# A change to a kernel

A Trainium2 kernel in raw Bass. Each change is traced through the code before it is run; then its result is given, and at the end why.

## The inputs

From the reference program:

~~~python
kernel_name = 'mk_decoder_postln_d1_seqx_r8_0e14db'
~~~

The reference program's inputs, by name, type and shape:

~~~text
x: float32 [32, 56, 128]
ctx_1024: float32 [32, 1500, 128]
L0_attn_w_attn: float32 [128, 384]
L0_attn_b_attn: float32 [384]
L0_attn_w_proj: float32 [128, 128]
L0_attn_b_proj: float32 [128]
L0_xattn_wq: float32 [128, 128]
L0_xattn_wk: float32 [128, 128]
L0_xattn_wv: float32 [128, 128]
L0_xattn_wo: float32 [128, 128]
L0_xattn_rel_bias: float32 [32, 16]
L0_ffn_w1_w: float32 [512, 128]
L0_ffn_w1_s: float32 [512]
L0_ffn_w2_w: float32 [512, 128]
L0_ffn_w2_s: float32 [512]
L0_ffn_h1_w: float32 [512, 512]
L0_ffn_h1_s: float32 [512]
L0_ffn_h2_w: float32 [512, 512]
L0_ffn_h2_s: float32 [512]
L0_ffn_w3_w: float32 [128, 512]
L0_ffn_w3_s: float32 [128]
~~~

## The kernel

This version passes the check below. Parts that the changes do not touch are left out, as marked.

~~~python
from contextlib import ExitStack
import numpy as np
import concourse.bass as bass
from concourse import mybir
F32 = mybir.dt.float32
BF16 = mybir.dt.bfloat16
ALU = mybir.AluOpType
ACT = mybir.ActivationFunctionType
AX = mybir.AxisListType
B, T, C, S = 32, 56, 128, 1500
H, DH = 16, 8
HID = 512
P = 128
EPS = 1e-5
TOK = B * T
GB = 8
NG = B // GB
GT = GB * T
TT = 2 * T
NTG = GT // TT
PAIRS = H // 2
SLOTS = 6
KRUNS = (3, 2, 1)
QPART = (0, 0, 0, 1, 1, 2)
ROWS = 2 * SLOTS * DH
C_ROW = ROWS
M_ROW = ROWS + 3
AUG = ROWS + 6
HT = H * T
HALF = HT // 2
ST = -(-S // P)
CH = 500
NCH = S // CH
NEAR = 146
URANGE = NEAR + T - 1
VG = 6
# ... lines 37 to 42 stand in the diff
    pass
def setup_block(nc, d, m):
    with ExitStack() as ctx:
        sem = lambda n: ctx.enter_context(nc.semaphore(n))
        rel = ctx.enter_context(nc.sbuf_tensor("rel", [32, H], F32))
        onehot = ctx.enter_context(nc.sbuf_tensor("onehot", [32, URANGE], F32))
        u_sb = ctx.enter_context(nc.sbuf_tensor("u_sb", [H, URANGE], F32))
        far = ctx.enter_context(nc.sbuf_tensor("far", [1, H], F32))
        c_row = ctx.enter_context(nc.sbuf_tensor("c_row", [1, HT], F32))
        c_rest = ctx.enter_context(nc.sbuf_tensor("c_rest", [1, HT], F32))
        c_parts = ctx.enter_context(nc.sbuf_tensor("c_parts", [1, 3, HT], BF16))
        u_ps = ctx.enter_context(nc.psum_tensor("u_ps", [H, 512], F32))
        t_ps = ctx.enter_context(nc.psum_tensor("t_ps", [P, 2, 512], F32))
        s_load, s_c, s_cd = sem("su_load"), sem("su_c"), sem("su_cd")
        s_mem, s_u, s_ue = sem("su_mem"), sem("su_u"), sem("su_ue")
        s_ud, s_un, s_t, s_te, s_kz = sem("su_ud"), sem("su_un"), sem("su_t"), sem("su_te"), sem("su_kz")
        s_cr = sem("su_cr")
        block = ctx.enter_context(nc.Block())
        @block.sync
        def _(sp):
            sp.dma_start(rel[:, :], d["rel_bias"]).then_inc(s_load, 16)
            sp.dma_start(onehot[:, :], d["onehot"]).then_inc(s_load, 16)
            sp.dma_start(m.ident[:, :], d["ident"]).then_inc(s_load, 16)
            sp.dma_start(far[:, :], d["rel_bias"][31:32, :]).then_inc(s_c, 16)
            sp.wait_ge(s_ue, 1)
            sp.dma_start(d["skew"], u_sb[:, :].unsqueeze(1).broadcast_to([H, T, URANGE])).then_inc(s_ud, 16)
            sp.wait_ge(s_ud, 16)
            flat = d["skew"].rearrange("(p a) t u -> a p (t u)", a=2)
            for a in range(2):
                src = flat[a][:, T - 1:T - 1 + T * (URANGE - 1)].rearrange("p (t u) -> t p u", t=T)
                sp.dma_start(m.near_nat[a * T:(a + 1) * T, :, :], src[:, :, 0:NEAR]).then_inc(s_un, 16)
            sp.wait_ge(s_mem, 1)
            sp.wait_ge(s_cd, 3)
            for r in range(4):
                sp.dma_start(m.qst[C_ROW:C_ROW + 3, r, :, :].rearrange("i p c -> i (p c)"),
# ... lines 78 to 80 left out
        def _(pool):
            areas = [(m.qst[:, :, :, :], 0.0)] + [(m.kst[ROWS:P, r, :, :], 0.0) for r in range(2)]
            areas += [(m.kst[ROWS:AUG, r, :, :], 1.0) for r in range(2)]
            areas += [(m.vals[:, r, :, :], 1.0) for r in range(2)]
            for n, (area, value) in enumerate(areas):
# ... lines 86 to 89 left out
        def _(pe):
# ... lines 91 to 93 left out
            for p in range(PAIRS):
# ... lines 95 to 100 left out
        def _(dve):
# ... lines 102 to 107 left out
            nc.vector.tensor_tensor(c_rest[:, :], c_row[:, :], c_parts[:, 0, :], ALU.subtract).then_inc(s_cr, 1)
# ... lines 109 to 111 left out
            nc.vector.tensor_tensor(c_parts[:, 2, :], c_rest[:, :], c_parts[:, 1, :], ALU.subtract).then_inc(s_cd, 1)
            dve.wait_ge(s_u, 1)
            nc.vector.tensor_copy(u_sb[:, :], u_ps[:, 0:URANGE]).then_inc(s_ue, 1)
            for p in range(PAIRS):
                dve.wait_ge(s_t, p + 1)
                nc.vector.tensor_copy(m.near_t0[:, p * TT:(p + 1) * TT], t_ps[:, 0, 0:TT])
                nc.vector.tensor_copy(m.near_t1[:, p * TT:(p + 1) * TT],
                                      t_ps[0:NEAR - P, 1, 0:TT]).then_inc(s_te, 1)
def self_attention_block(nc, d, m):
    with ExitStack() as ctx:
        sem = lambda n: ctx.enter_context(nc.semaphore("sa_" + n))
        sb = lambda n, sh, dt=F32: ctx.enter_context(nc.sbuf_tensor(n, sh, dt))
# ... lines 124 to 131 left out
        at, res = sb("at", [C, NG, GT]), sb("res", [TT, NG, NTG, C])
# ... lines 133 to 136 left out
        ps = ctx.enter_context(nc.psum_tensor("sa_ps", [P, 8, 512], F32))
        s_ld, s_xn = sem("ld"), sem("xn")
        s_q, s_k, s_v, s_qe, s_ke, s_ve = (sem(n) for n in ("q", "k", "v", "qe", "ke", "ve"))
        s_s, s_sm, s_sub, s_e, s_p = (sem(n) for n in ("s", "sm", "sub", "e", "p"))
        s_pt, s_pte, s_o, s_oe, s_y, s_ye = (sem(n) for n in ("pt", "pte", "o", "oe", "y", "ye"))
        s_var, s_sd, s_x1, s_x1t, s_x1e = (sem(n) for n in ("var", "sd", "x1", "x1t", "x1e"))
        s_qx, s_q1, s_qr, s_q3, s_out, s_ch, s_xb = (sem(n) for n in ("qx", "q1", "qr", "q3", "out", "ch", "xb"))
# ... lines 144 to 147 left out
        def _(sp):
            for dst, src in ((wqkv, d["w_attn"]), (bqk, d["b_qk"]), (wproj, d["w_proj"]),
                             (wq, d["wq"]), (mask, d["mask"])):
                sp.dma_start(dst[:, :], src).then_inc(s_ld, 16)
# ... lines 152 to 160 left out
            sp.wait_ge(s_out, 16 * SLOTS * NG)
        @block.gpsimd
        def _(pool):
# ... lines 164 to 166 left out
            nc.gpsimd.tensor_tensor(xb[:, :, :], xn[:, :, :],
                                    bproj[:, :].unsqueeze(1).broadcast_to([TT, NG * NTG, C]),
                                    ALU.add).then_inc(s_xb, 1)
        @block.tensor
        def _(pe):
            pe.wait_ge(s_ld, NLD)
            for g, st in tau_stages:
                if st == 0:
                    if g:
                        pe.wait_ge(s_qe, g)
                        pe.wait_ge(s_ke, g)
                        pe.wait_ge(s_ve, g)
                    xg = xt[:, g * GT:(g + 1) * GT]
                    nc.tensor.matmul(ps[:, 0, 0:GT], wqkv[:, 0:C], xg, start=True, stop=True).then_inc(s_q, 1)
                    nc.tensor.matmul(ps[:, 1, 0:GT], wqkv[:, C:2 * C], xg, start=True, stop=True).then_inc(s_k, 1)
                    for b in range(GB):
                        mm = nc.tensor.matmul(ps[0:T, 2 + b // 4, (b % 4) * C:(b % 4 + 1) * C],
                                              xt[:, g * GT + b * T:g * GT + (b + 1) * T], wqkv[:, 2 * C:3 * C],
                                              start=True, stop=True)
                    mm.then_inc(s_v, 1)
                if st == 1:
# ... lines 188 to 191 left out
                    for b in range(GB):
                        mm = nc.tensor.matmul(ps[0:T, 4, b * T:(b + 1) * T], qt[:, g, b * T:(b + 1) * T],
                                              kt[:, g, b * T:(b + 1) * T], start=True, stop=True)
                    mm.then_inc(s_s, 1)
                if st == 2:
# ... lines 197 to 199 left out
                    for b in range(GB):
                        mm = nc.tensor.transpose(ps[0:T, 5, b * T:(b + 1) * T], sc[:, g, b, :], m.ident[0:T, 0:T])
                    mm.then_inc(s_pt, 1)
                if st == 3:
                    pe.wait_ge(s_pte, g + 1)
                    pe.wait_ge(s_ve, g + 1)
                    if g:
                        pe.wait_ge(s_oe, g)
                    for b in range(GB):
                        mm = nc.tensor.matmul(ps[:, 6, b * T:(b + 1) * T], v[:, g, b, :],
                                              pt[:, g, b * T:(b + 1) * T], start=True, stop=True)
                    mm.then_inc(s_o, 1)
                if st == 4:
# ... lines 213 to 215 left out
                    for i in range(NTG):
                        mm = nc.tensor.matmul(ps[0:TT, 7, i * C:(i + 1) * C], at[:, g, i * TT:(i + 1) * TT],
                                              wproj[:, :], start=True, stop=True)
                    mm.then_inc(s_y, 1)
                if st == 5:
# ... lines 221 to 224 left out
                    for i in range(NTG):
                        mm = nc.tensor.transpose(ps[:, 5, i * TT:(i + 1) * TT], m.x1[:, g * NTG + i, :],
                                                 m.ident[0:TT, 0:TT])
                    mm.then_inc(s_x1t, 1)
# ... lines 229 to 235 left out
        def _(act):
            act.wait_ge(s_ld, NLD)
            for g, st in tau_stages:
                if st == 0:
                    act.wait_ge(s_q, g + 1)
# ... lines 241 to 244 left out
                if st == 3:
                    act.wait_ge(s_o, g + 1)
                    nc.scalar.copy(at[:, g, :], ps[:, 6, 0:GT]).then_inc(s_oe, 1)
# ... lines 248 to 251 left out
                if st == 5:
                    act.wait_ge(s_x1t, g + 1)
                    nc.scalar.copy(x1t[:, g, :], ps[:, 5, 0:GT]).then_inc(s_x1e, 1)
                if st == 6:
                    act.wait_ge(s_qx, g + 1)
                    nc.scalar.copy(qpart[:, 0, g * GT:(g + 1) * GT], ps[:, 4, 0:GT]).then_inc(s_q1, 1)
        @block.vector
        def _(dve):
            count = [0]
            def link(ins):
                count[0] += 1
                ins.then_inc(s_ch, 1)
                dve.wait_ge(s_ch, count[0])
            dve.wait_ge(s_ld, NLD)
            for g, st in tau_stages:
                scg = sc[:, g, :, :]
                bc = lambda a: a[:, g, :].unsqueeze(2).broadcast_to([T, GB, T])
                if st == 0:
                    dve.wait_ge(s_k, g + 1)
                    nc.vector.tensor_scalar(kt[:, g, :], ps[:, 1, 0:GT], bqk[:, 1:2], None, ALU.add).then_inc(s_ke, 1)
                    dve.wait_ge(s_v, g + 1)
                    nc.vector.tensor_tensor(v[:, g, :, :], ps[0:T, 2:4, :].rearrange("p a (b c) -> p (a b) c", b=4),
                                            bv[:, :].unsqueeze(1).broadcast_to([T, GB, C]), ALU.add).then_inc(s_ve, 1)
                if st == 1:
                    dve.wait_ge(s_s, g + 1)
                    nc.vector.scalar_tensor_tensor(
                        out=scg, in0=ps[0:T, 4, 0:GT].rearrange("p (b s) -> p b s", b=GB), scalar=float(C) ** -0.5,
                        in1=mask[:, :].unsqueeze(1).broadcast_to([T, GB, T]), op0=ALU.mult, op1=ALU.add).then_inc(s_sm, 1)
                    dve.wait_ge(s_sm, g + 1)
                    link(nc.vector.tensor_reduce(smx[:, g, :], scg, AX.X, ALU.max))
                    nc.vector.tensor_tensor(scg, scg, bc(smx), ALU.subtract).then_inc(s_sub, 1)
                if st == 2:
                    dve.wait_ge(s_e, g + 1)
                    link(nc.vector.tensor_reduce(ssum[:, g, :], scg, AX.X, ALU.add))
                    link(nc.vector.reciprocal(srec[:, g, :], ssum[:, g, :]))
                    nc.vector.tensor_tensor(scg, scg, bc(srec), ALU.mult).then_inc(s_p, 1)
                    dve.wait_ge(s_pt, g + 1)
                    nc.vector.tensor_copy(pt[:, g, :], ps[0:T, 5, 0:GT]).then_inc(s_pte, 1)
                if st == 4:
                    dve.wait_ge(s_y, g + 1)
                    dve.wait_ge(s_xb, 2)
                    nc.vector.tensor_tensor(res[:, g, :, :].rearrange("p i c -> p (i c)"), ps[0:TT, 7, :],
                                            xb[:, g * NTG:(g + 1) * NTG, :].rearrange("p i c -> p (i c)"),
                                            ALU.add).then_inc(s_ye, 1)
                    dve.wait_ge(s_ye, g + 1)
                    for i in range(NTG):
                        ins = nc.vector.bn_stats(stats[:, g, i, :], res[:, g, i, :])
                    link(ins)
                    for i in range(NTG):
                        ins = nc.vector.bn_aggr(mv[:, g, i, :], stats[:, g, i, :])
                    ins.then_inc(s_var, 1)
                    dve.wait_ge(s_sd, g + 1)
                    link(nc.vector.reciprocal(rstd[:, g, :], sd[:, g, :]))
                    for i in range(NTG):
                        ins = nc.vector.tensor_scalar(m.x1[:, g * NTG + i, :], res[:, g, i, :], mv[:, g, i, 0:1],
                                                      rstd[:, g, i:i + 1], ALU.subtract, ALU.mult)
                    ins.then_inc(s_x1, 1)
                if st == 6:
                    q = lambda i: qpart[:, i, g * GT:(g + 1) * GT]
                    dve.wait_ge(s_q1, g + 1)
                    nc.vector.tensor_tensor(qrest[:, g, :], ps[:, 4, 0:GT], q(0), ALU.subtract).then_inc(s_qr, 1)
                    dve.wait_ge(s_qr, g + 1)
                    link(nc.vector.tensor_copy(q(1), qrest[:, g, :]))
                    nc.vector.tensor_tensor(q(2), qrest[:, g, :], q(1), ALU.subtract).then_inc(s_q3, 1)
def cross_attention_block(nc, d, m):
    with ExitStack() as ctx:
        sem = lambda n: ctx.enter_context(nc.semaphore("ca_" + n))
# ... lines 319 to 328 stand in the diff
        st_ps = ctx.enter_context(nc.psum_tensor("st_ps", [P, 2, 2, 512], F32))
# ... lines 330 to 390 stand in the diff
                    mm = nc.tensor.matmul(pv_ps[32 * q:32 * q + 32, A_COLS:A_COLS + B_COLS],
                                          m.vals[0:K, u % 2, j, 32 * (4 + g):32 * (5 + g)],
                                          e_sb[0:K, j % 4, off:off + B_COLS],
                                          start=False, stop=(j >= ST - 2), skip_group_check=True)
                mm.then_inc(s_pv, 1)
# ... lines 396 to 499 stand in the diff
                        dve.wait_ge(s_rc, b)
                        nc.vector.tensor_tensor(m.xh[:, :, bass.ds((b - 1) * T, T)],
# ... lines 502 to 537 stand in the diff
                        w = b * ST + j
                        if j < 2:
                            act.wait_ge(s_nb, 2 * b + j + 1)
                        act.wait_ge(s_st, w + 1)
                        wait(act, s_pv, w - 3)
# ... lines 543 to 601 stand in the diff
                        src = d["kparts"][r, a, 0:parts, :, c * CH:(c + 1) * CH]
# ... lines 603 to 643 stand in the diff
    with ExitStack() as ctx:
        sem = lambda n: ctx.enter_context(nc.semaphore("ff_" + n))
        sb = lambda n, sh, dt=F32: ctx.enter_context(nc.sbuf_tensor(n, sh, dt))
        wo = sb("wo", [P, PIECES, C])
        w1, w2, w3 = sb("w1", [C, HID]), sb("w2", [C, HID]), sb("w3", [P, KC, C])
        h1, h2 = sb("h1", [P, KC, HID]), sb("h2", [P, KC, HID])
        scales, s3 = sb("scales", [P, 4, KC]), sb("s3", [TT, C])
        res, x2 = sb("f_res", [TT, NG, NTG, C]), sb("x2", [TT, NG, NTG, C])
        stats, mv = sb("f_stats", [TT, NG, NTG, 6]), sb("f_mv", [TT, NG, NTG, 2])
        sd, rstd, eps = sb("f_sd", [TT, NG, NTG]), sb("f_rstd", [TT, NG, NTG]), sb("f_eps", [TT, 1])
        x2t = sb("x2t", [C, NG, GT])
        gate, ha, hb = sb("gate", [P, 2, GT]), sb("ha", [P, KC, NG, GT]), sb("hb", [P, KC, NG, GT])
        y3, out = sb("y3", [TT, 2, NTG, C]), sb("out_sb", [TT, NG, NTG, C])
        ps = ctx.enter_context(nc.psum_tensor("ff_ps", [P, 8, 512], F32))
        s_ld, s_y, s_ye, s_var, s_sd, s_x2, s_t, s_te = (sem(n) for n in ("ld", "y", "ye", "var", "sd", "x2", "t", "te"))
        s_mm, s_g, s_u, s_h1, s_h2, s_y3, s_y3e = (sem(n) for n in ("mm", "g", "u", "h1", "h2", "y3", "y3e"))
        s_out, s_o, s_ch, s_eps = (sem(n) for n in ("out", "o", "ch", "eps"))
        block = ctx.enter_context(nc.Block())
        NLD = 16 * 11
        RING = 6
        items = [("in", g, o, w) for g in range(NG) for o in range(KC) for w in range(2)]
        items += [("h1", g, o, 0) for g in range(NG) for o in range(KC)]
        items += [("h2", g, o, 0) for g in range(NG) for o in range(KC)]
        number = {it: n for n, it in enumerate(items)}
        def bank(n):
            return 2 + n % RING
        def free(pe, n):
            if n >= RING:
                kind, g, o, w = items[n - RING]
                s = {("in", 0): s_g, ("in", 1): s_u, ("h1", 0): s_h1, ("h2", 0): s_h2}[kind, w]
                pe.wait_ge(s, g * KC + o + 1)
        @block.sync
        def _(sp):
            sp.dma_start(wo[:, :, :], d["wo"]).then_inc(s_ld, 16)
            for dst, src in ((w1, "w1"), (w2, "w2")):
                sp.dma_start(dst[:, :], d[src]).then_inc(s_ld, 16)
            for dst, src in ((w3, "w3"), (h1, "h1"), (h2, "h2")):
                sp.dma_start(dst[:, :, :], d[src].rearrange("(k p) n -> p k n", p=P)).then_inc(s_ld, 16)
# ... lines 682 to 693 left out
        def _(pe):
            pe.wait_ge(s_ld, NLD)
            def project(g):
                if g:
                    pe.wait_ge(s_ye, g)
                for i in range(NTG):
                    t0 = g * GT + i * TT
                    for k in range(PIECES):
                        mm = nc.tensor.matmul(ps[0:TT, 0, i * C:(i + 1) * C], m.xh[:, k, t0:t0 + TT], wo[:, k, :],
                                              start=(k == 0), stop=(k == PIECES - 1))
                mm.then_inc(s_y, 1)
            def transposes(g):
# ... lines 706 to 708 left out
                for i in range(NTG):
                    mm = nc.tensor.transpose(ps[:, 1, i * TT:(i + 1) * TT], x2[:, g, i, :], m.ident[0:TT, 0:TT])
                mm.then_inc(s_t, 1)
            def product(n):
                kind, g, o, w = items[n]
                free(pe, n)
                if kind == "in":
                    pe.wait_ge(s_te, g + 1)
                    mm = nc.tensor.matmul(ps[:, bank(n), 0:GT], (w1, w2)[w][:, o * P:(o + 1) * P], x2t[:, g, :],
                                          start=True, stop=True)
                else:
                    weights, src, s = (h1, ha, s_u) if kind == "h1" else (h2, hb, s_h1)
                    pe.wait_ge(s, (g + 1) * KC)
                    for k in range(KC):
                        mm = nc.tensor.matmul(ps[:, bank(n), 0:GT], weights[:, k, o * P:(o + 1) * P], src[:, k, g, :],
                                              start=(k == 0), stop=(k == KC - 1))
                mm.then_inc(s_mm, 1)
# ... lines 726 to 737 left out
            for g in range(NG):
# ... lines 739 to 741 left out
                for i in range(NTG):
                    for k in range(KC):
                        mm = nc.tensor.matmul(ps[0:TT, g % 2, i * C:(i + 1) * C], ha[:, k, g, i * TT:(i + 1) * TT],
                                              w3[:, k, :], start=(k == 0), stop=(k == KC - 1))
                mm.then_inc(s_y3, 1)
        @block.scalar
        def _(act):
# ... lines 749 to 753 left out
            def transposed(g):
                act.wait_ge(s_t, g + 1)
                nc.scalar.copy(x2t[:, g, :], ps[:, 1, 0:GT]).then_inc(s_te, 1)
            deviation(0)
            transposed(0)
            for g in range(NG):
                if g + 1 < NG:
                    deviation(g + 1)
                for o in range(KC):
# ... lines 763 to 766 left out
                    nc.scalar.activation(gate[:, o % 2, :], ps[:, bank(n), 0:GT], ACT.Silu,
                                         scale=scales[:, 0, o:o + 1]).then_inc(s_g, 1)
                if g + 1 < NG:
                    transposed(g + 1)
            for kind, row, dst, s in (("h1", 2, hb, s_h1), ("h2", 3, ha, s_h2)):
                for g in range(NG):
                    for o in range(KC):
                        n = number[kind, g, o, 0]
                        act.wait_ge(s_mm, n + 1)
                        nc.scalar.activation(dst[:, o, g, :], ps[:, bank(n), 0:GT], ACT.Gelu,
                                             scale=scales[:, row, o:o + 1]).then_inc(s, 1)
# ... lines 778 to 780 left out
        def _(dve):
            count = [0]
            def link(ins):
                count[0] += 1
                ins.then_inc(s_ch, 1)
                dve.wait_ge(s_ch, count[0])
            def norm(g, dst, done, last=0):
                for i in range(NTG):
                    ins = nc.vector.bn_stats(stats[:, g, i, :], res[:, g, i, :])
                link(ins)
                for i in range(NTG):
                    ins = nc.vector.bn_aggr(mv[:, g, i, :], stats[:, g, i, :])
                ins.then_inc(s_var, 1)
                dve.wait_ge(s_sd, last + g + 1)
                link(nc.vector.reciprocal(rstd[:, g, :], sd[:, g, :]))
                for i in range(NTG):
                    ins = nc.vector.tensor_scalar(dst[:, g, i, :], res[:, g, i, :], mv[:, g, i, 0:1],
                                                  rstd[:, g, i:i + 1], ALU.subtract, ALU.mult)
                ins.then_inc(done, 1)
# ... lines 800 to 827 left out
        sb = lambda n, sh, dt=F32: ctx.enter_context(nc.sbuf_tensor(n, sh, dt))
# ... lines 829 to 831 left out
        m.xh = sb("xh", [P, PIECES, TOK])
# ... lines 833 to 875 left out
    x, ctx = np.asarray(x), np.asarray(ctx_1024)
# ... lines 877 to 893 left out
    ins, d = {}, {}
# ... lines 895 to 900 left out
    d["qslots"] = nc.dram_tensor("qslots", (2, SLOTS, C // 2, TOK), BF16, kind="Internal").ap()
    d["kparts"] = nc.dram_tensor("kparts", (2, 2, 3, C // 2, S), BF16, kind="Internal").ap()
# ... lines 903 to 905 left out
~~~

## The check

Each version is built for the chip and then run in the instruction-level simulator with its race detector on. The run must end, and the outputs must be finite and agree with the reference within bounds. A version can fail by a data race, a semaphore race, a deadlock, NaN or inf, wrong values, a read of memory that it has not written, or a refusal by the build. The simulator fills memory that was never written with NaN and refuses most reads of bytes that still belong to an earlier tile.

## Change 1, to the kernel above

~~~diff
--- before.py
+++ after.py
@@ -37,6 +37,7 @@
 A_COLS, B_COLS = 3 * T, 2 * T
 PIECES = 5
 MASKED = -10000000000.0
+LOWEST = -3.0e38
 def st_rows(j):
     return min(P, S - j * P)
 class Shared:
@@ -319,10 +320,11 @@
         sb = lambda n, sh, dt=F32: ctx.enter_context(nc.sbuf_tensor(n, sh, dt))
         wk, wv = sb("wk", [C, C]), sb("wv", [C, C])
         sel = sb("sel", [P, 2, P])
-        ctxt = sb("ctxt", [C, 2, S])
-        kpart, krest = sb("kpart", [C, 3, S], BF16), sb("krest", [C, S])
+        ctxt = sb("ctxt", [C, 4, S])
+        kfull, kpart, krest = sb("kfull", [C, S]), sb("kpart", [C, 3, S], BF16), sb("krest", [C, S])
         e_sb = sb("e_sb", [P, 4, HT])
-        cmax, nmax = sb("cmax", [TT, NCH, PAIRS]), sb("nmax", [TT, PAIRS])
+        near_out = sb("near_out", [TT, 2, NEAR])
+        cmax, nmax = sb("cmax", [TT, 1 + NCH, PAIRS]), sb("nmax", [TT, PAIRS])
         nmp, nrest = sb("nmp", [PAIRS, 3, TT], BF16), sb("nrest", [PAIRS, TT])
         x_sb, rec = sb("x_sb", [P, PIECES * T]), sb("rec", [P, PIECES * T])
         max_ps = ctx.enter_context(nc.psum_tensor("max_ps", [P, 2, 512], F32))
@@ -330,61 +332,99 @@
         pv_ps = ctx.enter_context(nc.psum_tensor("pv_ps", [P, 512], F32))
         misc = ctx.enter_context(nc.psum_tensor("misc", [P, 512], F32))
         s_w = sem("w")
-        s_ctx = [sem(f"ctx{r}") for r in range(2)]
+        s_ctx = [sem(f"ctx{r}") for r in range(4)]
         s_kw, s_q = [sem(f"kw{i}") for i in range(3)], [sem(f"q{r}") for r in range(4)]
         s_kl = [[sem(f"kl{r}{c}") for c in range(NCH)] for r in range(2)]
         s_md = [sem(f"md{r}") for r in range(2)]
         s_mx, s_st, s_kp, s_vp, s_nt, s_pv, s_dn = (sem(n) for n in ("mx", "st", "kp", "vp", "nt", "pv", "dn"))
-        s_k1, s_k2, s_ve, s_ex, s_k3 = (sem(n) for n in ("k1", "k2", "ve", "ex", "k3"))
-        s_ns = sem("ns")
-        s_mr, s_nb, s_kr, s_nm, s_np, s_xr, s_rc, s_xh, s_ch = (
-            sem(n) for n in ("mr", "nb", "kr", "nm", "np", "xr", "rc", "xh", "ch"))
+        s_k1, s_kf, s_k2, s_ve, s_ex, s_xr = (sem(n) for n in ("k1", "kf", "k2", "ve", "ex", "xr"))
+        s_kr, s_k3 = sem("kr"), sem("k3")
+        s_mr, s_nb, s_nm, s_ns, s_np, s_rc, s_xh = (sem(n) for n in ("mr", "nb", "nm", "ns", "np", "rc", "xh"))
         block = ctx.enter_context(nc.Block())
         def wait(eng, s, v):
             if not isinstance(v, int) or v > 0:
                 eng.wait_ge(s, v)
-        def run(eng, iteration):
-            iteration(-1, 3)
-            for b in range(2):
-                iteration(b, b % 4)
-            with eng.Fori(2, B - 6, 4) as i:
-                for k in range(4):
-                    iteration(i + k, (2 + k) % 4)
-            for b in range(B - 6, B + 1):
-                iteration(b, b % 4)
+        def filled(n, u, ring, step):
+            if isinstance(n, int):
+                return step * (n // ring + 1)
+            return (n - u % ring) * (step // ring) + step
+        def run(iteration):
+            def whole(eng):
+                for b in range(FIRST, 2):
+                    iteration(b, b % 4)
+                with eng.Fori(2, B - 9, 4) as i:
+                    for k in range(4):
+                        iteration(i + k, (2 + k) % 4)
+                for b in range(B - 6, B + 1):
+                    iteration(b, b % 4)
+            return whole
         def live(b, lag=0):
             return not isinstance(b, int) or 0 <= b + lag < B
-        MAX_STEPS = 8
-        V0, DEN, NMT = 3, 7, 9
-        def max_items(step):
-            for n in range(3 * step, 3 * step + 3):
-                yield n, n // PAIRS, n % PAIRS
+        FIRST = -3
+        V0, DEN, K0, NMT = 2, 5, 6, 9
+        M0 = 8
+        CHUNKS = PAIRS * NCH
+        def max_items(b, j):
+            for i in range(2):
+                lag, n = (1, 2 * (j + ST - M0) + i) if j < M0 else (2, 2 * (j - M0) + i)
+                if live(b, lag):
+                    yield lag, n, n // PAIRS, n % PAIRS
+        MISC = [("v", V0 + i, 1) for i in range(3)] + [("den", DEN, -1)]
+        MISC += [("k", K0 + i, 3) for i in range(3)] + [("nmt", NMT, 1)]
+        def misc_read(b, user):
+            kind, step, lag = user
+            n = b + lag
+            if kind == "v":
+                return s_ve, 3 * n + step - V0 + 1
+            if kind == "k":
+                return s_kf, 3 * n + step - K0 + 1
+            return (s_rc, n + 1) if kind == "den" else (s_np, n + 1)
+        def misc_free(pe, b, kind, step):
+            at = next(i for i, x in enumerate(MISC) if x[:2] == (kind, step))
+            before = [(b, x) for x in MISC[:at]][::-1]
+            for back in range(1, 4):
+                before += [(b - back, x) for x in MISC[::-1]]
+            for bb, x in before:
+                if live(bb, x[2]):
+                    pe.wait_ge(*misc_read(bb, x))
+                    return
         @block.tensor
         def _(pe):
             pe.wait_ge(s_w, 16 * 4)
-            def k_projection(n, u, c):
-                if c == 0:
-                    pe.wait_ge(s_ctx[u % 2], 16 * (n // 2 + 1) if isinstance(n, int) else (n - u % 2) * 8 + 16)
-                nc.tensor.matmul(misc[:, 0:CH], wk[:, :], ctxt[:, u % 2, c * CH:(c + 1) * CH],
-                                 start=True, stop=True).then_inc(s_kp, 1)
-            def v_projection(n, u, c):
-                for i in range(4):
-                    j = 4 * c + i
-                    mm = nc.tensor.matmul(misc[0:st_rows(j), i * C:(i + 1) * C],
-                                          ctxt[:, u % 2, j * P:j * P + st_rows(j)], wv[:, :], start=True, stop=True)
-                mm.then_inc(s_vp, 1)
-            def values(n, u, j):
-                w = n * ST + j
-                wait(pe, s_ex, w + 1)
+            def scores(b, u, j):
+                if j == 0:
+                    pe.wait_ge(s_md[u % 2], filled(b, u, 2, 48))
+                wait(pe, s_ex, b * ST + j - 1)
+                K = st_rows(j)
+                for p in range(PAIRS):
+                    mm = nc.tensor.matmul(st_ps[0:K, j % 2, p // 4, (p % 4) * TT:(p % 4 + 1) * TT],
+                                          m.kst[:, u % 2, p, j * P:j * P + K], m.qst[:, u, p, :],
+                                          start=True, stop=True)
+                mm.then_inc(s_st, 1)
+            def max_chunk(b, u, item):
+                lag, n, c, p = item
+                nb, ub = b + lag, (u + lag) % 4
+                if n == 0:
+                    pe.wait_ge(s_q[ub], filled(nb, ub, 4, 32))
+                if p == 0:
+                    pe.wait_ge(s_kl[ub % 2][c], filled(nb, ub, 2, 96))
+                wait(pe, s_mr, nb * CHUNKS + n - 1)
+                nc.tensor.matmul(max_ps[0:TT, n % 2, 0:CH], m.qst[0:M_ROW, ub, p, :],
+                                 m.kst[0:M_ROW, ub % 2, p, c * CH:(c + 1) * CH],
+                                 start=True, stop=True).then_inc(s_mx, 1)
+            def values_a(n, u, j):
+                wait(pe, s_ex, n * ST + j + 1)
                 if j == 0:
                     wait(pe, s_xr, n)
                     wait(pe, s_ve, 3 * n + 3)
                 K = st_rows(j)
                 for g in range(4):
-                    mm = nc.tensor.matmul(pv_ps[32 * g:32 * g + 32, 0:A_COLS],
-                                          m.vals[0:K, u % 2, j, 32 * g:32 * g + 32],
-                                          e_sb[0:K, j % 4, g * A_COLS:(g + 1) * A_COLS],
-                                          start=(j == 0), stop=(j == ST - 1), skip_group_check=True)
+                    nc.tensor.matmul(pv_ps[32 * g:32 * g + 32, 0:A_COLS],
+                                     m.vals[0:K, u % 2, j, 32 * g:32 * g + 32],
+                                     e_sb[0:K, j % 4, g * A_COLS:(g + 1) * A_COLS],
+                                     start=(j == 0), stop=(j == ST - 1), skip_group_check=True)
+            def values_b(n, u, j):
+                K = st_rows(j)
                 for g in range(2):
                     q = g + 2 * (j % 2)
                     off = 4 * A_COLS + g * B_COLS
@@ -396,104 +436,67 @@
             def iteration(b, u):
                 for j in range(ST):
                     if live(b):
-                        if j == 0:
-                            pe.wait_ge(s_md[u % 2], 48 * (b // 2 + 1) if isinstance(b, int) else (b - u % 2) * 24 + 48)
-                        w = b * ST + j
-                        wait(pe, s_ex, w - 1)
-                        K = st_rows(j)
-                        for p in range(PAIRS):
-                            mm = nc.tensor.matmul(st_ps[0:K, j % 2, p // 4, (p % 4) * TT:(p % 4 + 1) * TT],
-                                                  m.kst[:, u % 2, p, j * P:j * P + K], m.qst[:, u, p, :],
+                        scores(b, u, j)
+                    chunks = list(max_items(b, j))
+                    if chunks:
+                        max_chunk(b, u, chunks[0])
+                    pv = (b - 1, (u + 3) % 4, ST - 2 + j) if j < 2 else (b, u, j - 2)
+                    if live(pv[0]):
+                        values_a(*pv)
+                    if chunks:
+                        max_chunk(b, u, chunks[1])
+                    if live(pv[0]):
+                        values_b(*pv)
+                    if V0 <= j < V0 + 3 and live(b, 1):
+                        misc_free(pe, b, "v", j)
+                        for i in range(4):
+                            t = 4 * (j - V0) + i
+                            mm = nc.tensor.matmul(misc[0:st_rows(t), i * C:(i + 1) * C],
+                                                  ctxt[:, (u + 1) % 4, t * P:t * P + st_rows(t)], wv[:, :],
                                                   start=True, stop=True)
-                        mm.then_inc(s_st, 1)
-                    if live(b, 1) and j < MAX_STEPS:
-                        n1, u1 = b + 1, (u + 1) % 4
-                        for n, c, p in max_items(j):
-                            if n == 0:
-                                pe.wait_ge(s_q[u1], 32 * ((b + 1) // 4 + 1) if isinstance(b, int)
-                                           else (b + 1 - u1) * 8 + 32)
-                            if p == 0:
-                                pe.wait_ge(s_kl[u1 % 2][c], 96 * ((b + 1) // 2 + 1) if isinstance(b, int)
-                                           else (b + 1 - u1 % 2) * 48 + 96)
-                            w = n1 * PAIRS * NCH + n
-                            wait(pe, s_mr, w - 1)
-                            nc.tensor.matmul(max_ps[0:TT, n % 2, 0:CH], m.qst[0:M_ROW, u1, p, :],
-                                             m.kst[0:M_ROW, u1 % 2, p, c * CH:(c + 1) * CH],
-                                             start=True, stop=True).then_inc(s_mx, 1)
-                    if j < 2:
-                        if live(b, -1):
-                            values(b - 1, (u + 3) % 4, ST - 2 + j)
-                    elif live(b):
-                        values(b, u, j - 2)
-                    if j < NCH and live(b, 2):
-                        if j == 0:
-                            wait(pe, s_np, b + 1)
-                        else:
-                            pe.wait_ge(s_kr, 3 * (b + 2) + j)
-                        k_projection(b + 2, u, j)
-                    if V0 <= j < V0 + 3 and live(b, 1):
-                        i = j - V0
-                        if i == 0:
-                            if live(b, 2):
-                                pe.wait_ge(s_kr, 3 * (b + 2) + 3)
-                            else:
-                                pe.wait_ge(s_np, b + 1)
-                        else:
-                            pe.wait_ge(s_ve, 3 * (b + 1) + i)
-                        v_projection(b + 1, (u + 1) % 4, i)
+                        mm.then_inc(s_vp, 1)
                     if j == DEN and live(b, -1):
-                        if live(b, 1):
-                            pe.wait_ge(s_ve, 3 * (b + 1) + 3)
+                        misc_free(pe, b, "den", j)
                         pe.wait_ge(s_xr, b)
-                        if not live(b):
-                            pe.wait_ge(s_rc, b - 1)
                         nc.tensor.matmul(misc[:, 0:A_COLS], sel[:, 0, :], x_sb[:, 0:A_COLS], start=True, stop=True)
                         nc.tensor.matmul(misc[:, A_COLS:A_COLS + B_COLS], sel[:, 1, :],
                                          x_sb[:, A_COLS:A_COLS + B_COLS], start=True, stop=True).then_inc(s_dn, 1)
+                    if K0 <= j < K0 + NCH and live(b, 3):
+                        c, un = j - K0, (u + 3) % 4
+                        misc_free(pe, b, "k", j)
+                        if c == 0:
+                            pe.wait_ge(s_ctx[un], filled(b + 3, un, 4, 16))
+                        nc.tensor.matmul(misc[:, 0:CH], wk[:, :], ctxt[:, un, c * CH:(c + 1) * CH],
+                                         start=True, stop=True).then_inc(s_kp, 1)
                     if j == NMT and live(b, 1):
+                        misc_free(pe, b, "nmt", j)
                         pe.wait_ge(s_nm, b + 2)
-                        wait(pe, s_rc, b)
-                        if not live(b, -1):
-                            pe.wait_ge(s_ve, 3 * (b + 1) + 3)
                         nc.tensor.transpose(misc[0:PAIRS, 0:TT], nmax[:, :], m.ident[0:TT, 0:TT]).then_inc(s_nt, 1)
-            for c in range(NCH):
-                if c:
-                    pe.wait_ge(s_kr, c)
-                k_projection(0, 0, c)
-            pe.wait_ge(s_kr, NCH)
-            run(pe, iteration)
+            run(iteration)(pe)
         @block.vector
         def _(dve):
-            def k_rest(n, c):
-                wait(dve, s_k1, 3 * n + c + 1)
-                if c == 0:
-                    wait(dve, s_k3, n)
-                nc.vector.tensor_tensor(krest[:, c * CH:(c + 1) * CH], misc[:, 0:CH],
-                                        kpart[:, 0, c * CH:(c + 1) * CH], ALU.subtract).then_inc(s_kr, 1)
             def iteration(b, u):
                 for j in range(ST):
                     if j < 2 and live(b):
-                        near, K = (m.near_t0, P) if j == 0 else (m.near_t1, NEAR - P)
                         dve.wait_ge(s_st, b * ST + j + 1)
-                        t = st_ps[0:K, j, :, 0:HALF]
-                        nc.vector.tensor_tensor(t, t, near[0:K, :].rearrange("p (a c) -> p a c", a=2),
-                                                ALU.add).then_inc(s_nb, 1)
-                    if live(b, 1) and j < MAX_STEPS:
-                        for n, c, p in max_items(j):
-                            w = (b + 1) * PAIRS * NCH + n
-                            dve.wait_ge(s_mx, w + 1)
-                            if c == 0:
-                                near = max_ps[0:TT, n % 2, 0:NEAR]
-                                nc.vector.tensor_tensor(near, near, m.near_nat[:, p, :], ALU.add).then_inc(s_ch, 1)
-                                dve.wait_ge(s_ch, (b + 1) * PAIRS + p + 1)
-                            nc.vector.tensor_reduce(cmax[:, c, p:p + 1], max_ps[0:TT, n % 2, 0:CH],
-                                                    AX.X, ALU.max).then_inc(s_mr, 1)
-                    if j < NCH and live(b, 2):
-                        k_rest(b + 2, j)
-                    if j == 1 and live(b, -1):
-                        dve.wait_ge(s_pv, b * ST)
-                        wait(dve, s_xh, b - 1)
-                        nc.vector.tensor_copy(x_sb[:, :], pv_ps[:, 0:PIECES * T]).then_inc(s_xr, 1)
+                        if j == 0:
+                            t, near = st_ps[:, 0, :, 0:HALF], m.near_t0[:, :].rearrange("p (a c) -> p a c", a=2)
+                        else:
+                            t = st_ps[0:NEAR - P, 1, :, 0:HALF].rearrange("p a (h t) -> p a h t", t=T)
+                            t = t[:, :, :, T - NEAR + P:T]
+                            near = m.near_t1[:, :].rearrange("p (a h t) -> p a h t", a=2, t=T)
+                            near = near[:, :, :, T - NEAR + P:T]
+                        nc.vector.tensor_tensor(t, t, near, ALU.add).then_inc(s_nb, 1)
+                    for lag, n, c, p in max_items(b, j):
+                        dve.wait_ge(s_mx, (b + lag) * CHUNKS + n + 1)
+                        ins = nc.vector.tensor_reduce(cmax[:, c, p:p + 1],
+                                                      max_ps[0:TT, n % 2, (NEAR if c == 0 else 0):CH],
+                                                      AX.X, ALU.max)
+                        if c == 0:
+                            ins = nc.vector.tensor_tensor_reduce(
+                                out=near_out[:, n % 2, :], in0=max_ps[0:TT, n % 2, 0:NEAR], in1=m.near_nat[:, p, :],
+                                scale=1.0, scalar=LOWEST, op0=ALU.add, op1=ALU.max, accum_out=cmax[:, NCH, p:p + 1])
+                        ins.then_inc(s_mr, 1)
                     if j == DEN and live(b, -1):
                         dve.wait_ge(s_dn, b)
                         nc.vector.reciprocal(rec[:, :], misc[:, 0:PIECES * T]).then_inc(s_rc, 1)
@@ -502,36 +505,39 @@
                                                 x_sb[:, :].rearrange("p (i t) -> p i t", i=PIECES),
                                                 rec[:, :].rearrange("p (i t) -> p i t", i=PIECES),
                                                 ALU.mult).then_inc(s_xh, 1)
-                    if j == MAX_STEPS and live(b, 1):
-                        dve.wait_ge(s_mr, (b + 2) * PAIRS * NCH)
+                    if j == M0 - 1 and live(b, 1):
+                        dve.wait_ge(s_mr, (b + 2) * CHUNKS)
                         nc.vector.tensor_reduce(nmax[:, :], cmax[:, :, :].rearrange("q c p -> q p c"), AX.X, ALU.max,
                                                 negate=True).then_inc(s_nm, 1)
                     if j == NMT and live(b, 1):
+                        steps = 3 * (b + 1)
                         dve.wait_ge(s_nt, b + 2)
-                        wait(dve, s_md[u % 2], 48 * ((b + 2) // 2) if isinstance(b, int) else (b - u % 2) * 24 + 48)
+                        if live(b):
+                            dve.wait_ge(s_md[u % 2], filled(b, u, 2, 48))
                         nc.vector.tensor_copy(nmp[:, 0, :], misc[0:PAIRS, 0:TT]).then_inc(s_ns, 1)
-                        dve.wait_ge(s_ns, 3 * (b + 1) + 1)
+                        dve.wait_ge(s_ns, steps + 1)
                         nc.vector.tensor_tensor(nrest[:, :], misc[0:PAIRS, 0:TT], nmp[:, 0, :],
                                                 ALU.subtract).then_inc(s_ns, 1)
-                        dve.wait_ge(s_ns, 3 * (b + 1) + 2)
+                        dve.wait_ge(s_ns, steps + 2)
                         nc.vector.tensor_copy(nmp[:, 1, :], nrest[:, :]).then_inc(s_ns, 1)
-                        dve.wait_ge(s_ns, 3 * (b + 1) + 3)
+                        dve.wait_ge(s_ns, steps + 3)
                         nc.vector.tensor_tensor(nmp[:, 2, :], nrest[:, :], nmp[:, 1, :],
                                                 ALU.subtract).then_inc(s_np, 1)
-            for c in range(NCH):
-                k_rest(0, c)
-            run(dve, iteration)
+            run(iteration)(dve)
         @block.scalar
         def _(act):
-            def k_first(n, c):
-                wait(act, s_kp, 3 * n + c + 1)
-                if c == 0:
-                    wait(act, s_kw[0], 16 * n)
-                nc.scalar.copy(kpart[:, 0, c * CH:(c + 1) * CH], misc[:, 0:CH]).then_inc(s_k1, 1)
-            def k_second(n):
-                act.wait_ge(s_kr, 3 * n + 3)
-                wait(act, s_kw[1], 16 * n)
-                nc.scalar.copy(kpart[:, 1, :], krest[:, :]).then_inc(s_k2, 1)
+            def v_copy(b, u, c):
+                act.wait_ge(s_vp, 3 * (b + 1) + c + 1)
+                src = misc[:, :].rearrange("p (i n) -> p i n", i=4)
+                dst = m.vals[:, (u + 1) % 2, 4 * c:4 * c + 4, :]
+                parts = ((P, 0, 4),) if c < 2 else ((P, 0, 3), (st_rows(ST - 1), 3, 4))
+                for K, a, z in parts:
+                    nc.scalar.copy(dst[0:K, a:z, 0:128].rearrange("p i (g n) -> p i g n", g=4)[:, :, :, 0:24],
+                                   src[0:K, a:z, 0:96].rearrange("p i (g n) -> p i g n", g=4))
+                    ins = nc.scalar.copy(
+                        dst[0:K, a:z, 128:192].rearrange("p i (g n) -> p i g n", g=2)[:, :, :, 0:16],
+                        src[0:K, a:z, 96:128].rearrange("p i (g n) -> p i g n", g=2))
+                ins.then_inc(s_ve, 1)
             def iteration(b, u):
                 for j in range(ST):
                     if live(b):
@@ -543,59 +549,53 @@
                         K = st_rows(j)
                         nc.scalar.activation(e_sb[0:K, j % 4, :].rearrange("p (a c) -> p a c", a=2),
                                              st_ps[0:K, j % 2, :, 0:HALF], ACT.Exp).then_inc(s_ex, 1)
-                    if j < NCH and live(b, 2):
-                        k_first(b + 2, j)
+                    if j == 0 and live(b, 2):
+                        act.wait_ge(s_kr, b + 3)
+                        wait(act, s_kw[1], 16 * (b + 2))
+                        nc.scalar.copy(kpart[:, 1, :], krest[:, :]).then_inc(s_k2, 1)
+                    if j == 1 and live(b, -1):
+                        act.wait_ge(s_pv, b * ST)
+                        wait(act, s_xh, b - 1)
+                        nc.scalar.copy(x_sb[:, :], pv_ps[:, 0:PIECES * T]).then_inc(s_xr, 1)
                     if V0 <= j < V0 + 3 and live(b, 1):
-                        c = j - V0
+                        v_copy(b, u, j - V0)
+                    if K0 <= j < K0 + NCH and live(b, 3):
+                        c = j - K0
+                        act.wait_ge(s_kp, 3 * (b + 3) + c + 1)
                         if c == 0:
-                            wait(act, s_pv, b * ST)
-                        act.wait_ge(s_vp, 3 * (b + 1) + c + 1)
-                        src = misc[:, :].rearrange("p (i n) -> p i n", i=4)
-                        dst = m.vals[:, (u + 1) % 2, 4 * c:4 * c + 4, :]
-                        full = 4 if c < 2 else 3
-                        for K, a, z in ((P, 0, full), (st_rows(ST - 1), 3, 4)):
-                            if a == z or (c < 2 and a == 3):
-                                continue
-                            nc.scalar.copy(dst[0:K, a:z, 0:128].rearrange("p i (g n) -> p i g n", g=4)[:, :, :, 0:24],
-                                           src[0:K, a:z, 0:96].rearrange("p i (g n) -> p i g n", g=4))
-                            ins = nc.scalar.copy(
-                                dst[0:K, a:z, 128:192].rearrange("p i (g n) -> p i g n", g=2)[:, :, :, 0:16],
-                                src[0:K, a:z, 96:128].rearrange("p i (g n) -> p i g n", g=2))
-                        ins.then_inc(s_ve, 1)
-                    if j == V0 and live(b, 2):
-                        k_second(b + 2)
-            for c in range(NCH):
-                k_first(0, c)
-            k_second(0)
-            run(act, iteration)
+                            wait(act, s_kw[0], 16 * (b + 3))
+                            wait(act, s_kr, b + 3)
+                        cols = slice(c * CH, (c + 1) * CH)
+                        nc.scalar.copy(kpart[:, 0, cols], misc[:, 0:CH]).then_inc(s_k1, 1)
+                        nc.scalar.copy(kfull[:, cols], misc[:, 0:CH]).then_inc(s_kf, 1)
+            run(iteration)(act)
         @block.gpsimd
         def _(pool):
-            def third(n):
-                pool.wait_ge(s_k2, n + 1)
-                wait(pool, s_kw[2], 16 * n)
-                nc.gpsimd.tensor_tensor(kpart[:, 2, :], krest[:, :], kpart[:, 1, :], ALU.subtract).then_inc(s_k3, 1)
-            third(0)
-            run(pool, lambda b, u: third(b + 2) if live(b, 2) else None)
+            def iteration(b, u):
+                if live(b, 2):
+                    pool.wait_ge(s_k2, b + 3)
+                    wait(pool, s_kw[2], 16 * (b + 2))
+                    nc.gpsimd.tensor_tensor(kpart[:, 2, :], krest[:, :], kpart[:, 1, :],
+                                            ALU.subtract).then_inc(s_k3, 1)
+                if live(b, 3):
+                    pool.wait_ge(s_kf, 3 * (b + 3) + 3)
+                    wait(pool, s_k3, b + 3)
+                    nc.gpsimd.tensor_tensor(krest[:, :], kfull[:, :], kpart[:, 0, :],
+                                            ALU.subtract).then_inc(s_kr, 1)
+            run(iteration)(pool)
         @block.sync
         def _(sp):
-            for dst, src in ((wk, d["wk"]), (wv, d["wv"])):
-                sp.dma_start(dst[:, :], src).then_inc(s_w, 16)
-            for i in range(2):
-                sp.dma_start(sel[:, i, :], d["sel"][i]).then_inc(s_w, 16)
             def load_ctx(n, u):
-                if not (isinstance(n, int) and n < 2):
-                    sp.wait_ge(s_vp, 3 * (n - 2) + 3)
-                    sp.wait_ge(s_kp, 3 * (n - 2) + 3)
-                sp.dma_start(ctxt[:, u % 2, :], d["ctxT"][bass.ds(n * C, C), :]).then_inc(s_ctx[u % 2], 16)
-            def store_k(n, u):
-                for i, (s, v) in enumerate(((s_k1, 3 * n + 3), (s_k2, n + 1), (s_k3, n + 1))):
-                    sp.wait_ge(s, v)
-                    sp.dma_start(d["kparts"][u % 2, :, i, :, :], kpart[:, i, :]).then_inc(s_kw[i], 16)
-            def load_k(u, c, stored):
+                sp.dma_start(ctxt[:, u, :], d["ctxT"][bass.ds(n * C, C), :]).then_inc(s_ctx[u], 16)
+            def load_q(n, u):
+                for a in range(2):
+                    sp.dma_start(m.qst[a * SLOTS * DH:(a + 1) * SLOTS * DH, u, :, a * T:(a + 1) * T],
+                                 d["qslots"][a, :, :, bass.ds(n * T, T)].rearrange(
+                                     "i (e p) t -> (i e) p t", e=DH)).then_inc(s_q[u], 16)
+            def store_k(u, i):
+                sp.dma_start(d["kparts"][u % 2, :, i, :, :], kpart[:, i, :]).then_inc(s_kw[i], 16)
+            def load_k(u, c):
                 r = u % 2
-                if c == 0:
-                    for i in range(3):
-                        sp.wait_ge(s_kw[i], stored)
                 for a in range(2):
                     row = a * SLOTS * DH
                     for parts in KRUNS:
@@ -603,41 +603,46 @@
                         sp.dma_start(m.kst[row:row + parts * DH, r, :, c * CH:(c + 1) * CH],
                                      src.rearrange("i (e p) s -> (i e) p s", e=DH)).then_inc(s_kl[r][c], 16)
                         row += parts * DH
-            def load_q(n, u):
-                for a in range(2):
-                    sp.dma_start(m.qst[a * SLOTS * DH:(a + 1) * SLOTS * DH, u, :, a * T:(a + 1) * T],
-                                 d["qslots"][a, :, :, bass.ds(n * T, T)].rearrange(
-                                     "i (e p) t -> (i e) p t", e=DH)).then_inc(s_q[u], 16)
-            def store_max(n, u):
-                sp.wait_ge(s_np, n + 1)
-                for i in range(3):
-                    sp.dma_start(m.qst[M_ROW + i:M_ROW + i + 1, u, :, :], nmp[:, i, :]).then_inc(s_md[u % 2], 16)
             def iteration(b, u):
-                n, un = b + 2, (u + 2) % 4
-                stored = 16 * (n + 1)
-                if not isinstance(n, int):
+                stored = 16 * (b + 3)
+                if not isinstance(b, int):
                     stored = sp.snap(sp.to_reg(stored))
+                if live(b, 4):
+                    if live(b):
+                        sp.wait_ge(s_vp, 3 * b + 3)
+                        sp.wait_ge(s_kp, 3 * b + 3)
+                    load_ctx(b + 4, u)
                 if live(b, 2):
-                    if not (isinstance(n, int) and n < 4):
-                        sp.wait_ge(s_st, (n - 3) * ST)
-                    load_q(n, un)
-                    store_k(n, un)
+                    if live(b, -2):
+                        sp.wait_ge(s_st, (b - 1) * ST)
+                    load_q(b + 2, (u + 2) % 4)
+                    sp.wait_ge(s_k2, b + 3)
+                    store_k(u, 1)
+                    sp.wait_ge(s_k3, b + 3)
+                    store_k(u, 2)
                 for c in range(NCH):
+                    if c == 2:
+                        if live(b, 3):
+                            sp.wait_ge(s_k1, 3 * (b + 3) + 3)
+                            store_k(u + 1, 0)
+                        if live(b, 1):
+                            sp.wait_ge(s_np, b + 2)
+                            for i in range(3):
+                                sp.dma_start(m.qst[M_ROW + i:M_ROW + i + 1, (u + 1) % 4, :, :],
+                                             nmp[:, i, :]).then_inc(s_md[(u + 1) % 2], 16)
                     if live(b, 2):
-                        if not (isinstance(n, int) and n < 2):
-                            sp.wait_ge(s_st, (n - 2) * ST + min(ST, -(-(c + 1) * CH // P)))
-                        load_k(un, c, stored)
-                    if c == 0 and live(b, 3):
-                        load_ctx(b + 3, (u + 3) % 4)
-                    if c == 1 and live(b, 1):
-                        store_max(b + 1, (u + 1) % 4)
+                        if live(b):
+                            sp.wait_ge(s_st, b * ST + min(ST, -(-(c + 1) * CH // P)))
+                        if c == 0:
+                            for i in range(3):
+                                sp.wait_ge(s_kw[i], stored)
+                        load_k(u, c)
+            for dst, src in ((wk, d["wk"]), (wv, d["wv"])):
+                sp.dma_start(dst[:, :], src).then_inc(s_w, 16)
+            for i in range(2):
+                sp.dma_start(sel[:, i, :], d["sel"][i]).then_inc(s_w, 16)
             load_ctx(0, 0)
-            load_ctx(1, 1)
-            load_q(0, 0)
-            store_k(0, 0)
-            for c in range(NCH):
-                load_k(0, c, 16)
-            run(sp, iteration)
+            run(iteration)(sp)
             sp.wait_ge(s_xh, B)
 def ffn_block(nc, d, m):
     KC = HID // P
~~~

### Trace

1. Hunks in order.
- LOWEST is added.
- SBUF: ctxt goes from 2 to 4 slots; kfull and near_out are new; cmax gains a row. PSUM tensors keep their 8 banks.
- Semaphores: s_ctx becomes 4, s_kf is added, s_ch is dropped.
- `run` starts at FIRST = -3 and the loop bound becomes B-9; `filled`, `misc_free` are new, and `max_items` is rewritten.
- PE: max items spread over two iterations, K projection runs three batches ahead, values split.
- DVE: narrowed near add; `tensor_tensor_reduce` replaces the in-place add.
- ACT: x_sb copy, kpart 0 and kfull. Pool: both K residuals. SP: reordered loads and stores.

2. Loop. B = 32, so `Fori(2, 23, 4)` gives i = 2, 6, ..., 22 with an exclusive end. That covers b = 2..25, and the tail starts at 26. The largest dynamic context index is 22+3+4 = 29, inside 32. With u = b%4, (-3)%4 = 1, so `load_ctx(b+4, u)` puts batch 1 in slot 1. `filled` for n=6, ring 4, step 32 gives (6-2)*8+32 = 64, equal to 32*(1+1).

3. Space. New bytes per partition: ctxt +12000, kfull 6000, near_out 1168, cmax +32. The cross-attention set is about 66072 bytes (ctxt 24000, e_sb 14336, kpart 9000, krest 6000, kfull 6000, the rest small). Shared tensors inferred from use: kst 48000, xh 35840, vals 18432, x1 8192, near tables 11840, qst 7168, ident 512, about 129984. The total is near 196 KB. The Trainium skill's SBUF page gives about 208 KiB usable (212992 bytes), leaving some 16 KB. Shared declarations are left out, but the printed uses fit.

4. Are all 24 max items of a batch issued once, in order? Batch n gets items 0..7 at iteration n-2, j = 8..11 (`2*(j - M0) + i`), and 8..23 at n-1, j = 0..7 (`2*(j+4)+i`). PE and DVE use the same generator. Item w waits `s_mr >= w-1`, which frees its bank from item w-2. Batch 0 begins at b = -2; b = -3 yields nothing.

5. Does the max stay right? For c = 0 the first reduce covers columns 146..499, and the fused instruction covers 0..145 with near_nat added, into cmax row 3. Every p has c = 0 once, so row 3 is filled before nmax is formed at j = 7, after `dve.wait_ge(s_mr, (b + 2) * CHUNKS)`. Only the second instruction increments s_mr, but VectorE is FIFO. The fused one has one PSUM input and one SBUF input, which is legal. near_out alternates slots; reuse sits behind s_mx, itself behind s_mr of item n-2. Items of the following batch write cmax only at j = 8, after nmax was queued on the same engine.

6. Narrowed add at j = 1. Columns kept are t = 38..55 of rows s = 128..145. From the skew, the value at (t, s) is u[T-1-t+s]. The dropped entries have s-t >= 91, i.e. index >= 146 = NEAR. Are those zero? The passing kernel omits the table for every s >= 146, whose smallest s-t is 91 (t = 55). So distances from 91 upward already had to contribute nothing; the dropped entries belong to that class. The views have three free dimensions, [2, 8, 18], on both operands. near_t1 was written for 18 rows from `t_ps[0:NEAR - P, ...]`, matching the unsliced read.

7. K pipeline, batch n made at iteration n-3. ACT at j = 6..8 writes kpart[0] (s_k1) and kfull (s_kf). Pool waits s_kf 3n+3 and s_k3 n, then writes krest (s_kr n+1). At iteration n-2, j = 0, ACT waits `s_kr >= b+3` = n+1 and writes kpart[1]; Pool then writes kpart[2].
- Overwriting kpart[0] and kfull waits s_kw[0] 16n and s_kr n.
- Overwriting krest waits s_k3, and the earlier s_k2 wait covers ACT's read.
- Overwriting kpart[1] needs s_kr of the new batch, which followed s_k3 of the old one.
- Pool instructions are not barriers between cores, but each dependency has a semaphore wait.

8. kparts in DRAM. `store_k(u+1, 0)` at b writes batch b+3 over batch b+1. It waits s_k1, whose projection at j = 6 follows in PE order the s_kl wait of item 16 (c = 2) of batch b+1 at j = 4. All three chunk loads have therefore landed. Parts 1 and 2 of b+2 wait s_k2, set after an exp of batch b, whose scores follow the s_kl waits of b. Reads back wait all s_kw at 16(b+3): part 0 was stored in iteration b-1.

9. kst and qst reuse. Chunk c of b+2 waits s_st b*12 + 4, 8, 12, which covers scores' columns through 512, 1024, 1500. load_q waits s_st (b-1)*12 for the slot of b-2. For nmp, DVE waits s_md of batch b before overwriting.

10. misc bank order per iteration: v 2..4, den 5, k 6..8, nmt 9. `misc_free` waits the previous live user. At b = 5, k6 waits den's s_rc 5; v2 waits the nmt of b = 4, s_np 6, which is n+1 for n = 5; k7 waits s_kf 25. At b = 32, den finds den of b = 31: s_rc 31. At b = -3, k6 finds none. Waiting s_kf also covers the k1 copy, earlier on ACT.

11. The removed `wait(act, s_pv, b*ST)` in the V copy: is vals of batch b-1 still being read? At j = 1 ACT now waits `s_pv, b * ST` for x_sb, ahead of V0 = 2. That closes it. x_sb overwrites wait s_xh b-1, and PE starts new pv sums only after s_xr. values_a still sets its start flags in all four quadrants before values_b; the interposed max matmul uses another bank.

12. ctxt: V of b+1 has no own s_ctx wait, but K of b+1 waited for that slot two iterations earlier. Slot reuse waits s_vp and s_kp 3b+3.

13. Deadlock check, iteration b. SP's c = 2 point needs K at j = 8 and nmt at j = 9. PE there needs s_kl chunk 0 of b+2, which SP issued at c = 0 after s_st b*12+4. s_nm comes from DVE j = 7. The next scores need s_md, sent before the c = 2 load; item 16 needs that load only at j = 4 of b+1. At b = -2, s_kw[0] comes from iteration -3. No cycle appears.

14. Weighing: nothing traced ends in a fault. The riskiest new access is the V copy into vals without its own wait, closed by `act.wait_ge(s_pv, b * ST)` at j = 1. What remains is builder acceptance of the fused reduce and of the loop bound 23, on which the Trainium skill does not say. Forecast: it should pass.

Verdict before the run: it passes the check (chance of passing: 82 in 100).

### Result

The version failed with a data race.

~~~text
RaceCondition: Single-core race (core 0)
WRITE(cmax) without proper synchronization with prior op READ(cmax) which is DVE instruction #167, but this WRITE is only synchronized with DVE instructions through #166.
Prior Instruction I-4483 : DVE TensorReduce wait:S[ca_mr]>=24 out=[dt.float32@nmax_set:[[8, 112], [1, 8]]] in=[dt.float32@cmax_set:[[32, 112], [1, 8], [8, 4]]] op=AluOpType.max axis=AxisListType.X negate=True  update:S[ca_nm]++1
Current Instruction I-4485 : DVE TensorReduce wait:S[ca_mx]>=25 out=[dt.float32@cmax_set:[[32, 112], [1, 1]]] in=[dt.float32@max_ps_set+146:[[1024, 112], [1, 354]]] op=AluOpType.max axis=AxisListType.X 
~~~

## Trying a fix

The prior I-4483 is the nmax reduction, DVE instruction #167, reading cmax after `ca_mr>=24`. The current I-4485 waits `ca_mx>=25` and reads max_ps from column 146: item n=0 of batch 1, overwriting cmax at b=-1, j=8. The DVE's s_mr wait covers writers only through #166. Matmul w=24 waits just `s_mr >= 23`, so s_mx=25 proves nothing about #167. Step 5 takes queue order as completion. The change's `M0 = 8` schedule and `j == M0 - 1` place the reads immediately before the next batch's writes. The DVE must see s_nm >= b+lag before item 0, which covers all later cmax writes too. An s_nm wait on the PE would also do, but would hold the matmul needlessly. The near_out, rec, nrest and nmp reuses already have semaphore chains.

~~~diff
--- before.py
+++ after.py
@@ -489,4 +489,6 @@
                         nc.vector.tensor_tensor(t, t, near, ALU.add).then_inc(s_nb, 1)
                     for lag, n, c, p in max_items(b, j):
+                        if n == 0:
+                            wait(dve, s_nm, b + lag)
                         dve.wait_ge(s_mx, (b + lag) * CHUNKS + n + 1)
                         ins = nc.vector.tensor_reduce(cmax[:, c, p:p + 1],
~~~

Batch n's first cmax write now waits for n completed nmax reductions. Batch 0 skips the wait; batch 1 waits for one, issued at j=7 before the wait at j=8, and every later batch follows that order. No tile or semaphore is added. The wait's producer precedes it on the DVE and depends only on earlier items, so no deadlock follows. A fault later in the pipeline could still have been hidden, since the run stopped at b=-1; the recounted chains make that unlikely. Chance of passing: 85 in 100.

The patched version passed the check.

The passing run confirms the cause and that the added `wait(dve, s_nm, b + lag)` cures it; the patched version was not run on a chip. The wait keeps the single `cmax` and the change's schedule. The only order it adds is that item 0's reduction starts after the `nmax` reduction has completed; the matmuls of items 0 and 1 may still run ahead. No hidden fault appeared, and no other printed place needs mending.

## Why change 1 failed

The rule comes from the message: a DVE write to `cmax` must be synchronized past the earlier DVE instruction that read it, so queue order is not accepted.

Before the change, the next batch's items began at j = 0 of the next iteration, after `dve.wait_ge(s_nt, b + 2)` at j = 9. The transpose behind that wait itself waits for `s_nm`.

On a chip the effect is unclear: the Trainium skill's VectorE page measures stale same-engine read-after-write, which does not decide this write-after-read.

The trace in hindsight. Step 5 went wrong. It found the exact pair, then closed it: "Items of the following batch write cmax only at j = 8, after nmax was queued on the same engine." Being queued was taken as having finished reading.

The printed code shows the gap. In the failing version the one waiter on `s_nm` is the transpose at `NMT`, j = 9, one step too late for writes at j = 8. The code around it chains dependent DVE instructions by semaphore, for example with `s_ns`.

Step 5's "VectorE is FIFO" is a different claim and is not what failed: there the second instruction increments a semaphore after the first, and the patched version still increments `s_mr` only on the second. Step 14 repeated the false close by saying that nothing traced ends in a fault. The item numbers of step 4 and the `misc_free` values of step 10 hold.

To carry over. When a software pipeline lets the next batch's writes begin earlier, check for each reused buffer slot that a wait or an explicit drain covering completion of the last read still comes before the first new write, even when both are on VectorE.
